# A change to a kernel

A Trainium2 kernel in Tile. Each change is traced through the code before it is run; then its result is given, and at the end why.

## The inputs

From the reference program:

~~~python
kernel_name = 'mk_adaln_d1_jaxref_r4_9b2dc8'
~~~

The reference program's inputs, by name, type and shape:

~~~text
L0_attn_x: float32 [4, 512, 512]
L0_attn_ln1_g: float32 [512]
L0_attn_ln1_b: float32 [512]
L0_attn_ln2_g: float32 [512]
L0_attn_ln2_b: float32 [512]
L0_attn_tm_decay: float32 [512]
L0_attn_tm_first: float32 [512]
L0_attn_tm_mk: float32 [1, 1, 512]
L0_attn_tm_mv: float32 [1, 1, 512]
L0_attn_tm_mr: float32 [1, 1, 512]
L0_attn_Wk: float32 [512, 512]
L0_attn_Wv: float32 [512, 512]
L0_attn_Wr: float32 [512, 512]
L0_attn_Wo: float32 [512, 512]
L0_attn_cm_mk: float32 [1, 1, 512]
L0_attn_cm_mr: float32 [1, 1, 512]
L0_attn_Wkey: float32 [2048, 512]
L0_attn_Wval: float32 [512, 2048]
L0_attn_Wcr: float32 [512, 512]
L0_ffn_Wsh_up: float32 [2, 512, 256]
L0_ffn_Wsh_down: float32 [2, 256, 512]
L0_ffn_Wrt_up: float32 [16, 512, 256]
L0_ffn_Wrt_down: float32 [16, 256, 512]
L0_ffn_W_router: float32 [512, 16]
L0_c: float32 [4, 512]
L0_wmod: float32 [512, 3072]
~~~

## The kernel

This version passes the check below. Parts that the changes do not touch are left out, as marked.

~~~python
from contextlib import ExitStack
import concourse.bass as bass
import concourse.tile as tile
from concourse import mybir
from concourse.masks import make_identity
from concourse._compat import with_exitstack
F32 = mybir.dt.float32
I32 = mybir.dt.int32
AF = mybir.ActivationFunctionType
ALU = mybir.AluOpType
AX = mybir.AxisListType
P = 128
B, T, H = 4, 512, 512
NT = T // P
NK = H // P
FF = 4 * H
NF = FF // P
NG = FF // H
D = 256
ND = D // P
E_SH, E_RT = 2, 16
# ... lines 22 to 34 stand in the diff
(SA, CA, GA, SB, CB, GB) = range(6)
@with_exitstack
def adaln_block(
    ctx: ExitStack,
    tc: tile.TileContext,
    x: bass.AP,
    c_t: bass.AP,
    w_mod: bass.AP,
    vecs: bass.AP,
    wk_t: bass.AP,
    wv_t: bass.AP,
    wr_t: bass.AP,
    wo_t: bass.AP,
    wkey_t: bass.AP,
    wval_t: bass.AP,
    wcr_t: bass.AP,
    sh_up: bass.AP,
    sh_down: bass.AP,
    rt_up: bass.AP,
    rt_down: bass.AP,
    w_router: bass.AP,
    out: bass.AP,
):
    tc_guard = tc.manual_schedule(engines={getattr(mybir.EngineType, e) for e in ("PE", "DVE", "Activation", "Pool", "SP")})
    ctx.enter_context(tc_guard)
    nc = tc.nc
    SMALL = dict(allow_small_or_imprecise_dtypes=True)
    const = ctx.enter_context(tc.tile_pool(name="const", bufs=1))
    wpool = ctx.enter_context(tc.tile_pool(name="w", bufs=8))
    tpool = ctx.enter_context(tc.tile_pool(name="t", bufs=N_ROW_TILES))
    stat = ctx.enter_context(tc.tile_pool(name="stat", bufs=8))
    dram = ctx.enter_context(tc.tile_pool(name="dram", bufs=1, space=bass.MemoryType.DRAM))
# ... lines 67 to 73 stand in the diff
    def load_w(src, name, parts=1):
        w = w_tile(name)
        n = NK // parts
        rows = src.rearrange("(k p) o -> p k o", p=P)
        for i in range(parts):
            nc.sync.dma_start(w[:, i * n : (i + 1) * n, :], rows[:, i * n : (i + 1) * n, :])
        return w
    def load_mod(i, parts=1):
        return load_w(w_mod[:, i * H : (i + 1) * H], f"wmod_{i}", parts)
    def load_x(b, t, name):
        xt = row_tile(name)
        nc.sync.dma_start(xt, x[b, t * P : (t + 1) * P, :])
        return xt
    cs = const.tile([P, NK, B], F32, tag="cs", name="cs")
    nc.sync.dma_start(cs, c_t)
    vec = const.tile([P, 10, NK], F32, tag="vec", name="vec")
# ... lines 90 to 96 left out
    ident = const.tile([P, P], F32, tag="ident", name="ident")
    make_identity(nc, ident)
    minus_half = const.tile([P, 1], F32, tag="mhalf", name="minus_half")
    nc.gpsimd.memset(minus_half, -0.5)
    ones = const.tile([P, H], F32, tag="ones", name="ones")
    nc.gpsimd.memset(ones, 1.0)
    cs_wide = const.tile([P, NK, 32], F32, tag="cs_wide", name="cs_wide")
    nc.gpsimd.memset(cs_wide, 0.0)
    csig = const.tile([P, NK, B], F32, tag="csig", name="csig")
# ... lines 106 to 108 left out
    warm = bank("ps_warm", "acc")
    for i in range(N_WARM):
        nc.tensor.matmul(warm, ident, ones, start=(i == 0), stop=(i == N_WARM - 1))
    mod_d = dram.tile([6, B, H], F32, tag="mod", name="mod_d")
    def mod_products(rows):
        ps = bank(f"ps_mod_{rows[0]}", "acc")
        for k in range(NK):
            for j, i in enumerate(rows):
                nc.tensor.matmul(
# ... lines 118 to 122 left out
                    tile_position=(0, 32 * j),
                )
        return ps
    def mod_rows(rows, ps):
        row = row_tile(f"row_{rows[0]}")
        n_gates = sum(i in (GA, GB) for i in rows)
        if n_gates:
            at = slice(0, 32 * n_gates)
# ... lines 131 to 134 left out
        for j, i in enumerate(rows):
            at = slice(32 * j, 32 * j + B)
# ... lines 137 to 141 left out
    def spread(i, b):
        t = row_tile(f"mod_{i}_{b}")
        nc.sync.dma_start(t, mod_d[i, b : b + 1, :].broadcast_to([P, H]))
        return t
    def spread_first(i):
        ps = bank(f"ps_first_{i}", "ps")
# ... lines 148 to 176 left out
        nc.scalar.activation(n, src, AF.Identity, scale=rstd, bias=nm)
        return n
    def turned(xn, k, name, tag):
        ps = bank(f"ps_t_{name}_{k}", tag)
# ... lines 181 to 185 left out
        nc.scalar.activation(hT, ps, AF.Identity, scale=vec[:, gain, k : k + 1], bias=vec[:, bias, k : k + 1])
# ... lines 187 to 189 left out
        nc.scalar.activation(t, hT, AF.Copy, scale=vec[:, m, k : k + 1])
# ... lines 191 to 209 left out
    def mix_steps(xn, gain, bias, mixes, out, name, tag):
        ps = turned(xn, 0, name, tag)
        late = []
        yield
        for k in range(NK):
            ready, late = late, []
# ... lines 216 to 227 left out
    def time_front(b):
        xt = x1s[b]
# ... lines 230 to 254 left out
        yield from mix_steps(xn, LN1_G, LN1_B, (MK, MV, MR), time_mixes[b], f"ln1_{b}", "acc")
    def channel_front(b, tag):
        xt = x1s[b]
        s, xn = {}, {}
        for half in (0, 2, 4):
# ... lines 260 to 298 left out
        nc.scalar.activation(e2, ps_k, AF.Relu, scale=-1.0, bias=over[:, 1, m : m + 1])
        nc.scalar.activation(e1, ps_k, AF.Relu, bias=over[:, 0, m : m + 1])
        nc.scalar.activation(e2, e2, AF.Exp, scale=-1.0)
        nc.scalar.activation(e1, e1, AF.Exp, scale=-1.0)
        nc.scalar.activation(e1, e1, AF.Copy, scale=0.0)
# ... lines 304 to 312 left out
        nc.scalar.activation(er, ps_r, AF.Exp, scale=-1.0)
# ... lines 314 to 320 left out
        ps = bank(f"ps_k_{b}_{m}")
# ... lines 322 to 327 left out
        ps = bank(f"ps_v_{b}_{m}", tag)
# ... lines 329 to 334 left out
        ps = bank(f"ps_r_{b}_{m}")
# ... lines 336 to 346 left out
    def time_first():
        b = 0
        rws[b] = []
        xt = x1s[b]
# ... lines 351 to 392 left out
        rows = (GA, GB, CB, SB)
        ps = mod_products(rows)
# ... lines 395 to 415 left out
    def load_keys(b, p):
        lo = wpool.tile([P, 4, H], F32, tag="w", name=f"keys_{b}_{p}_lo")
        hi = wpool.tile([P, 4, H], F32, tag="w", name=f"keys_{b}_{p}_hi")
        blocks = [lo[:, i, :] for i in range(4)] + [hi[:, i, :] for i in range(3)]
        keys[b, p] = [t.rearrange("p (k f) -> p k f", k=NK // 2) for t in blocks]
        if b == 0:
            for i, f, h in ((A11, 0, 0), (A12, 0, 1), (S3, 1, 0), (A22, 1, 1)):
                at = f * (FF // 2) + p * HT
                rows = wkey_t[h * HT : (h + 1) * HT, at : at + HT]
# ... lines 425 to 436 left out
    def keep_keys(p):
        lo, hi = loaded.pop(p)
# ... lines 439 to 443 left out
    def load_quarter(b, q):
# ... lines 445 to 447 left out
        else:
            i, j = divmod(q, 2)
            rows = wval_t[i * (FF // 2) : (i + 1) * (FF // 2), j * HT : (j + 1) * HT]
            nc.sync.dma_start(w, rows.rearrange("(k p) o -> p k o", p=P))
        return w
    def value_sums():
        def load(n):
            t = [row_tile(f"wsum_{n}_{q}", (P, 2, HT)) for q in range(4)]
            for q in range(4):
                i, j = divmod(q, 2)
                at = i * (FF // 2) + n * 2 * P
                rows = wval_t[at : at + 2 * P, j * HT : (j + 1) * HT]
                nc.sync.dma_start(t[q], rows.rearrange("(k p) o -> p k o", p=P))
            return t
        def store(n, t):
            at = slice(n * 2 * HT, (n + 1) * 2 * HT)
# ... lines 464 to 481 left out
    def front_and_sums():
        sums = value_sums()
        next(sums)
        for i, _ in enumerate(channel_front(0, "acc")):
# ... lines 486 to 488 left out
        drain(gate_terms(0))
        yield
        drain(sums)
# ... lines 492 to 498 left out
    def channel_mix(b):
# ... lines 500 to 529 left out
        def gate(i, j, v, out):
            nc.scalar.activation(out, v, AF.Sigmoid)
            both = out.rearrange("p (t o) -> p t o", t=2)
            row = ga[:, None, j * HT : (j + 1) * HT].broadcast_to([P, 2, HT])
# ... lines 534 to 538 left out
        X = bank(f"ps_gx_{b}", "acc")
        gate_product(X, left["A11"], gate_block(0, 0), True)
        g1 = copied("g1", X)
# ... lines 542 to 597 left out
        for p in range(N_PAIR):
            k = keys.pop((b, p))
            X = bank(f"ps_kx_{b}_{p}", "acc")
# ... lines 601 to 633 left out
        def product(q, acts, ps, fresh, done=None, mid=None):
            w = quarters.pop((b, q))
            for half in range(2):
# ... lines 637 to 652 left out
                if done is not None:
# ... lines 654 to 657 left out
        def result(i, j, part):
            sr = srs[i, j]
            nc.vector.tensor_mul(sr, sr, part)
# ... lines 661 to 663 left out
        X = bank(f"ps_x_{b}", "acc")
        get(2)
        yield from product(Q11, a11, X, True, minus(a11, a21, a11), late)
        c1 = copied("c1", X)
        Y = bank(f"ps_y_{b}", "acc")
        get(3)
        yield from product(T2, a11, Y, True)
        u2 = row_tile(f"u2_{b}")
        nc.vector.tensor_add(u2, c1, Y)
        Z = bank(f"ps_z_{b}", "acc")
# ... lines 674 to 678 left out
        yield from product(Q21, a12, X, False, minus(a12, a12, a11))
        result(0, 0, X)
        get(6)
        yield from product(T3, a21, Y, False)
        nc.vector.tensor_add(c5, c5, Y)
        result(1, 1, c5)
        if b + 1 < B:
            load_keys(b + 1, 0)
            gas[b + 1] = spread(GA, b + 1)
        yield from product(Q22, a12, Z, False)
        nc.vector.tensor_add(u2, u2, Z)
        result(0, 1, u2)
        yield from product(T4, a22, Y, False)
# ... lines 692 to 710 stand in the diff
    def table(name, n=NT):
        return stat.tile([P, n, E_RT], F32, tag=name, name=name, bufs=1)
    def channel_back(b):
        last = b == B - 1
        cb, sb = spread(CB, b), spread(SB, b)
        xt = x1s[b]
        s, xn = {}, {}
        def pause(n):
            for _ in range(n if last else 0):
                yield
        def m(t):
            xn[t] = row_tile(f"h3r_{b}_{t}")
            modulated(xn[t], xt[t], s[t], cb, sb)
# ... lines 724 to 726 left out
        def chunk(k, ps):
            h = row_tile(f"h3_{b}_{k}", (P, T))
            if last and k % 2:
                nc.vector.tensor_copy(h, ps)
            else:
                nc.scalar.activation(h, ps, AF.Copy)
            h3s[b].append(h)
        for t in range(NT):
            s[t] = statistics(xt[t], f"ln3_{b}_{t}")
# ... lines 736 to 743 left out
        if not last:
            yield
        if last:
            pss = [bank(f"ps_t_ln3_{b}_{k}", "acc") for k in range(NK)]
            for t in range(NT):
                for k in range(NK):
                    nc.tensor.transpose(pss[k][:, t * P : (t + 1) * P], xn[t][:, k * P : (k + 1) * P], ident)
# ... lines 751 to 755 left out
        else:
            for half in (0, 2):
                pss = [turned(xn, k, f"ln3_{b}", "ps") for k in (half, half + 1)]
# ... lines 759 to 762 left out
        ps = bank(f"ps_l_{b}")
# ... lines 764 to 775 left out
        wide = [P, NT, E_RT]
        tiles = slice(b * NT, (b + 1) * NT)
        def widened(t):
            return t[:, :, None].broadcast_to(wide)
        def each(t):
            return t[:, None, :].broadcast_to(wide)
        logits = table("logits")
        nc.vector.tensor_reduce(
            logits,
            ps_l.rearrange("p (t k e) -> p t k e", t=NT, k=NK)[:, :, :, :E_RT].rearrange("p t k e -> p t e k"),
            AX.X,
            ALU.add,
        )
        red, total, probs = small("red", NT), small("total", NT), table("probs")
        nc.vector.tensor_reduce(red, logits, AX.X, ALU.max)
        nc.vector.tensor_tensor(probs, logits, widened(red), ALU.subtract)
        nc.scalar.activation(probs, probs, AF.Exp)
        yield
        nc.vector.tensor_reduce(total, probs, AX.X, ALU.add)
        nc.vector.reciprocal(total, total)
        nc.vector.tensor_tensor(probs, probs, widened(total), ALU.mult)
        for i in range(TOP):
            top, pick = gates[:, i, tiles], picks[i][:, tiles, :]
            nc.vector.tensor_reduce(top, probs, AX.X, ALU.max)
            nc.vector.tensor_tensor(pick, probs, widened(top), ALU.is_equal)
            nc.vector.tensor_tensor(pick, pick, each(order), ALU.mult)
            rank = small("rank", NT)
            nc.vector.tensor_reduce(rank, pick, AX.X, ALU.max)
            nc.vector.tensor_tensor(pick, pick, widened(rank), ALU.is_equal)
            if i == 0:
                nc.vector.scalar_tensor_tensor(probs, pick, -2.0, probs, ALU.mult, ALU.add)
        both = table("both")
        nc.vector.tensor_add(both, picks[0][:, tiles, :], picks[1][:, tiles, :])
        yield
        yield from pause(1)
        ps_n = bank(f"ps_n_{b}")
        W = NT * E_RT
        for j, mat in enumerate((ones[:, :P], ahead)):
            nc.tensor.matmul(ps_n[:, j * W : (j + 1) * W], mat, both.rearrange("p t e -> p (t e)"), start=True, stop=True)
        yield
# ... lines 816 to 866 stand in the diff
            for t in range(NT):
                n = b * NT + t
                nc.vector.tensor_scalar(
                    at_row[i][:, t, :], ramp, row_of[:, i, t : t + 1], number[:, n : n + 1], ALU.is_equal, ALU.mult
                )
# ... lines 872 to 897 stand in the diff
                        stop=(i == TOP - 1 and t == NT - 1),
# ... lines 899 to 943 stand in the diff
        wd = w[:, NK * D :].rearrange("p (k h) -> p k h", k=ND)
        return wu, wd
    def load_shared(e):
        wu, wd = expert_tile(f"wsh_{e}")
        nc.sync.dma_start(wu, sh_up[e].rearrange("(k p) d -> p k d", p=P))
        nc.sync.dma_start(wd, sh_down[e].rearrange("(k p) h -> p k h", p=P))
        return wu, wd
    def shared_up(b, halves=False):
        mids[b] = []
        for wu, _ in shared:
            for m in range(ND):
                ps = bank(f"ps_up_sh_{b}_{len(mids[b])}")
                for k in range(NK):
                    nc.tensor.matmul(
                        ps, wu[:, k, m * P : (m + 1) * P], h3s[b][k], start=(k == 0), stop=(k == NK - 1)
                    )
                    if halves and k % 2:
                        yield
                act = row_tile(f"mid_{b}_{len(mids[b])}", (P, T))
                nc.scalar.activation(act, ps, AF.Gelu)
                mids[b].append(act)
                if not halves:
                    yield
        h3s[b] = None
    def down_products(b, t, ps, js):
        for j in js:
            nc.tensor.matmul(
                ps,
                mids[b][j][:, t * P : (t + 1) * P],
                shared[j // ND][1][:, j % ND, :],
# ... lines 974 to 976 left out
    def scaled_onto(b, t, part):
        add = row_tile(f"add_{b}_{t}")
        nc.vector.tensor_mul(add, part, gbs[b])
        nc.vector.tensor_add(x1s[b][t], x1s[b][t], add)
    def down_bank(b, t):
        return bank(f"ps_down_sh_{b}_{t}", "acc")
    def shared_down(b, halves=False):
        for t in range(NT):
            ps = down_bank(b, t)
            if halves:
                down_products(b, t, ps, (0, 1))
                yield
                down_products(b, t, ps, (2, 3))
                yield
            else:
                down_products(b, t, ps, range(4))
# ... lines 993 to 1015 stand in the diff
            nc.tensor.transpose(ps[:, k * P : (k + 1) * P], xg[:, k * P : (k + 1) * P], ident)
        xt = row_tile(f"xt_{s}", (P, NK, P))
        nc.vector.tensor_copy(xt.rearrange("p k t -> p (k t)"), ps)
        return s, xt, wu, wd
    def up(s, xt, wu, wd):
        ps = bank(f"ps_up_{s}")
        for k in range(NK):
            nc.tensor.matmul(ps[:, :D], xt[:, k, :], wu[:, k, :], start=(k == 0), stop=(k == NK - 1))
        act = row_tile(f"act_{s}", (P, D))
        nc.scalar.activation(act, ps[:, :D], AF.Gelu)
        return s, act, wd
    def turn_mid(s, act, wd):
        ps = bank(f"ps_at_{s}", "acc")
        for j in range(ND):
            nc.tensor.transpose(ps[:, j * P : (j + 1) * P], act[:, j * P : (j + 1) * P], ident)
        at = row_tile(f"at_{s}", (P, ND, P))
        nc.vector.tensor_copy(at.rearrange("p k t -> p (k t)"), ps[:, : ND * P])
        return s, at, wd
    def down(s, at, wd):
        ps = bank(f"ps_down_{s}", "acc")
        for j in range(ND):
            nc.tensor.matmul(ps, at[:, j, :], wd[:, j, :], start=(j == 0), stop=(j == ND - 1))
# ... lines 1038 to 1057 stand in the diff
        got[b, t] = []
        for c in range(TOP):
            y = row_tile(f"y_{c}_{n}")
# ... lines 1061 to 1080 stand in the diff
        nc.sync.dma_start(out[b, t * P : (t + 1) * P, :], x1s[b][t])
    def weave(main, back, plan=()):
        plan = iter(plan)
        for _ in main:
            for _ in range(next(plan, 1)):
                next(back, None)
    def drain(back):
        for _ in back:
            pass
    def chained(*parts):
        for p in parts:
            yield from p()
    inv = const.tile([P, 5, NK], F32, tag="inv", name="inv")
    nc.vector.tensor_scalar(inv, vec[:, MK : CR + 1, :], -1.0, 1.0, ALU.mult, ALU.add)
    over = const.tile([P, 2, NK], F32, tag="over", name="over")
    nc.vector.tensor_scalar(over[:, 0, :], vec[:, FIRST, :], -NEG, None, ALU.add)
    nc.vector.tensor_scalar(over[:, 1, :], vec[:, FIRST, :], -1.0, NEG, ALU.mult, ALU.add)
    first = time_first()
    next(first)
    order = const.tile([P, E_RT], F32, tag="order", name="order")
    nc.gpsimd.iota(order, pattern=[[-1, E_RT]], base=E_RT, channel_multiplier=0, **SMALL)
    ramp = const.tile([P, P], F32, tag="ramp", name="ramp")
    nc.gpsimd.iota(ramp, pattern=[[1, P]], base=0, channel_multiplier=0, **SMALL)
# ... lines 1104 to 1111 stand in the diff
    )
    square = [P, E_RT, E_RT]
    upto = const.tile(square, F32, tag="upto", name="upto")
    nc.gpsimd.affine_select(
        upto,
        ones[:, 0:1, None].broadcast_to(square),
        pattern=[[1, E_RT], [-1, E_RT]],
        base=0,
        channel_multiplier=0,
        compare_op=ALU.is_ge,
        fill=0.0,
    )
    router = const.tile([P, NK, 32], F32, tag="router", name="router")
    nc.gpsimd.memset(router, 0.0)
    back = time_front(1)
    for _ in range(4):
        next(back)
    weave(first, back, (1, 1, 1, 1, 0, 0, 0))
    drain(back)
    for b in range(1, B):
        if b + 1 < B:
            back = chained(lambda: time_front(b + 1))
        else:
# ... lines 1135 to 1137 left out
            gas[0] = spread(GA, 0)
        weave(time_mix(b), back, (2, 2, 1, 2) if b == 1 else ())
        drain(back)
    nc.sync.dma_start(router[:, :, :E_RT], w_router.rearrange("(k p) e -> p k e", p=P))
    for b in range(B):
        parts = []
        if b + 1 < B:
            parts.append(lambda: channel_front(b + 1, "ps"))
        if b >= 1:
            parts.append(lambda: channel_back(b - 1))
        if b + 1 < B:
            parts.append(lambda: gate_terms(b + 1))
        back = chained(*parts)
# ... lines 1151 to 1204 stand in the diff
        for j in range(4):
            nc.tensor.matmul(
                ps[:, :HT],
                mids[B - 1][j][:, (NT - 1) * P :],
                shared[j // ND][1][:, j % ND, at],
                start=(j == 0),
                stop=(j == 3),
            )
        add = row_tile(f"add_last_{at.start}", (P, HT))
        nc.vector.tensor_mul(add, ps[:, :HT], gbs[B - 1][:, at])
        nc.vector.tensor_add(last[:, at], last[:, at], add)
        nc.sync.dma_start(out[B - 1, (NT - 1) * P :, at], last[:, at])
_VECS = ["ln1_g", "ln1_b", "ln2_g", "ln2_b", "tm_first", "tm_mk", "tm_mv", "tm_mr", "cm_mk", "cm_mr"]
def kernel(**inputs):
# ... lines 1219 to 1225 left out
    laid = {
# ... lines 1227 to 1230 left out
        "wk_t": a["L0_attn_Wk"].T,
        "wv_t": a["L0_attn_Wv"].T,
        "wr_t": a["L0_attn_Wr"].T,
        "wo_t": a["L0_attn_Wo"].T,
        "wkey_t": a["L0_attn_Wkey"].T,
        "wval_t": a["L0_attn_Wval"].T,
        "wcr_t": a["L0_attn_Wcr"].T,
        "sh_up": a["L0_ffn_Wsh_up"],
        "sh_down": a["L0_ffn_Wsh_down"],
        "rt_up": a["L0_ffn_Wrt_up"],
        "rt_down": a["L0_ffn_Wrt_down"],
# ... lines 1242 to 1244 left out
    arrays, args = {}, []
    for name, v in laid.items():
# ... lines 1247 to 1249 left out
        args.append(nc.dram_tensor(f"in_{name}_dram", v.shape, dt, kind="ExternalInput").ap())
    args.append(nc.dram_tensor("out_0_dram", (B, T, H), F32, kind="ExternalOutput").ap())
# ... lines 1252 to 1255 left out
~~~

## The check

Each version is built for the chip and then run in the instruction-level simulator with its race detector on. The run must end, and the outputs must be finite and agree with the reference within bounds. A version can fail by a data race, a semaphore race, a deadlock, NaN or inf, wrong values, a read of memory that it has not written, or a refusal by the build. The simulator fills memory that was never written with NaN and refuses most reads of bytes that still belong to an earlier tile. Tile gives a tile its slot at its first write; tiles of one tag take their slots in the order in which the code first writes them, while other ready work may be reordered; a deadlock over slots is found when the kernel is built.

## Change 1, to the kernel above

~~~diff
--- before.py
+++ after.py
@@ -22,13 +22,16 @@
 TOP = 2
 N = B * T
 NTT = B * NT
-N_SLOT = (TOP * N - E_RT) // P + E_RT
-ROWS = N_SLOT * P
-N_FIRST = 41
-N_SURE = TOP * (B - 1) * T // P
+PAIR = 2 * P
+SURE = PAIR + 32
+N_SURE = 2 * E_RT + E_RT * 32 // P
+N_LIST = N_SURE + E_RT
+N_OVER = TOP * -(-(N - SURE) // P)
+ROWS = (N_SURE + 1) * P
 EPS = 1e-5
 N_ROW_TILES = 64
 N_WARM = 6
+N_OWN = 16
 AHEAD = 3
 NEG = -1e38
 (LN1_G, LN1_B, LN2_G, LN2_B, FIRST, MK, MV, MR, CK, CR) = range(10)
@@ -67,7 +70,13 @@
     psum = ctx.enter_context(tc.tile_pool(name="psum", bufs=4, space=bass.MemoryType.PSUM))
     def bank(name, tag="ps"):
         return psum.tile([P, 512], F32, tag=tag, name=name)
+    own = []
     def row_tile(name, shape=(P, H)):
+        if own:
+            t = own[0]
+            own.append(own.pop(0))
+            t = t[: shape[0], : shape[1] * (shape[2] if len(shape) > 2 else 1)]
+            return t.rearrange("p (a b) -> p a b", b=shape[2]) if len(shape) > 2 else t
         return tpool.tile(list(shape), F32, tag="t", name=name)
     def w_tile(name):
         return wpool.tile([P, NK, H], F32, tag="w", name=name)
@@ -692,19 +701,18 @@
         nc.vector.tensor_add(c1, c1, Y)
         result(1, 0, c1)
         channel_mixes[b] = None
-    def slots_by(b):
-        return (TOP * (b + 1) * T - E_RT) // P + E_RT
     gates = const.tile([P, TOP, NTT], F32, tag="gates", name="gates")
     picks = [const.tile([P, NTT, E_RT], F32, tag=f"pick_{i}", name=f"pick_{i}") for i in range(TOP)]
     sums = const.tile([P, NTT + 1, E_RT], F32, tag="sums", name="sums")
-    begun = const.tile([P, B + 1, E_RT], F32, tag="begun", name="begun")
-    base = const.tile([P, B + 1], F32, tag="base", name="base")
-    off_last = const.tile([P, E_RT], F32, tag="off_last", name="off_last")
+    places = const.tile([P, NTT, E_RT], F32, tag="places", name="places")
+    to_row = const.tile([P, 3, E_RT], F32, tag="to_row", name="to_row")
     pos_i = const.tile([P, TOP, NTT], I32, tag="pos_i", name="pos_i")
-    token_sum = const.tile([N_SLOT, P], F32, tag="token_sum", name="token_sum")
-    token = const.tile([P, N_SLOT], I32, tag="token", name="token")
-    behind = const.tile([1, N_SLOT], F32, tag="behind", name="behind")
-    expert = [const.tile([1, n], I32, tag=f"expert_{n}", name=f"expert_{n}") for n in (N_SURE, N_SLOT)]
+    token_sum = const.tile([N_LIST, P], F32, tag="token_sum", name="token_sum")
+    token = const.tile([P, N_LIST], I32, tag="token", name="token")
+    over_list = const.tile([P, E_RT], F32, tag="over_list", name="over_list")
+    over_token = const.tile([P, 1], I32, tag="over_token", name="over_token")
+    over_expert = const.tile([1, 1], I32, tag="over_expert", name="over_expert")
+    extra = const.tile([P, E_RT], F32, tag="extra", name="extra")
     used = const.tile([1, 1], I32, tag="used", name="used")
     def small(name, n, dtype=F32):
         return stat.tile([P, n], dtype, tag=name, name=name, bufs=1)
@@ -816,51 +824,38 @@
         for t in range(NT):
             n = b * NT + t
             nc.vector.tensor_add(sums[:, n + 1, :], sums[:, n, :], ps_n[:, t * E_RT : (t + 1) * E_RT])
-        place = table("place")
+        place = places[:, tiles, :]
         nc.vector.tensor_tensor(
             place, sums[:, tiles, :], ps_n[:, W:].rearrange("p (t e) -> p t e", e=E_RT)[:, :NT], ALU.add
         )
-        fill, fill_i = small("fill", E_RT), small("fill_i", E_RT, I32)
-        nc.vector.tensor_scalar(fill, sums[:, (b + 1) * NT, :], float(P - 1), None, ALU.add)
-        nc.vector.tensor_copy(fill_i, fill)
-        nc.vector.tensor_scalar(fill_i, fill_i, 7, None, ALU.arith_shift_right)
-        nc.vector.tensor_copy(begun[:, b + 1, :], fill_i)
-        new, ends, off = small("new", E_RT), small("ends", E_RT), small("off", E_RT)
-        nc.vector.tensor_sub(new, begun[:, b + 1, :], begun[:, b, :])
-        sq = row_tile(f"sq_{b}", (P, E_RT, E_RT))
-        nc.vector.tensor_tensor(sq, upto, new[:, None, :].broadcast_to([P, E_RT, E_RT]), ALU.mult)
-        nc.vector.tensor_reduce(ends, sq, AX.X, ALU.add)
-        nc.vector.scalar_tensor_tensor(off, ends, base[:, b : b + 1], begun[:, b + 1, :], ALU.add, ALU.subtract)
-        if b == 0:
-            nc.vector.scalar_tensor_tensor(place, each(off), float(P), place, ALU.mult, ALU.add)
-            nc.vector.tensor_copy(off_last, off)
-        else:
-            step, ge = small("step", E_RT), table("ge")
-            nc.vector.tensor_sub(step, off, off_last)
-            nc.vector.tensor_tensor(ge, place, each(begun_rows[b]), ALU.is_ge)
-            nc.vector.tensor_tensor(ge, ge, each(step), ALU.mult)
-            nc.vector.tensor_tensor(ge, ge, each(off_last), ALU.add)
-            nc.vector.scalar_tensor_tensor(place, ge, float(P), place, ALU.mult, ALU.add)
+        row, ge = table("row"), table("ge")
+        nc.vector.tensor_tensor(row, place, each(to_row[:, 0, :]), ALU.add)
+        for i, bound in ((1, PAIR), (2, SURE)):
+            nc.vector.scalar_tensor_tensor(ge, place, float(bound), each(to_row[:, i, :]), ALU.is_ge, ALU.mult)
+            nc.vector.tensor_tensor(row, row, ge, ALU.add)
+        nc.vector.tensor_scalar(ge, place, float(SURE + P), float(4 * N_LIST * P), ALU.is_ge, ALU.mult)
+        nc.vector.tensor_tensor(row, row, ge, ALU.add)
         if not last:
             yield
         pos = stat.tile([P, TOP, NT], F32, tag="pos", name=f"pos_{b}", bufs=1)
         for i in range(TOP):
-            nc.vector.tensor_tensor(probs, picks[i][:, tiles, :], place, ALU.mult)
+            nc.vector.tensor_tensor(probs, picks[i][:, tiles, :], row, ALU.mult)
             nc.vector.tensor_reduce(pos[:, i, :], probs, AX.X, ALU.add)
         part = stat.tile([P, TOP, NT], I32, tag="part", name=f"part_{b}", bufs=1)
         slot_of, row_of = (stat.tile([P, TOP, NT], F32, tag=n, name=f"{n}_{b}", bufs=1) for n in ("slot_of", "row_of"))
-        nc.vector.tensor_copy(pos_i[:, :, tiles], pos)
-        nc.vector.tensor_scalar(part, pos_i[:, :, tiles], 7, None, ALU.arith_shift_right)
+        whole = pos_i[:, :, tiles]
+        nc.vector.tensor_copy(whole, pos)
+        nc.vector.tensor_scalar(part, whole, 7, None, ALU.arith_shift_right)
         nc.vector.tensor_copy(slot_of, part)
-        nc.vector.tensor_scalar(part, pos_i[:, :, tiles], P - 1, None, ALU.bitwise_and)
+        nc.vector.tensor_scalar(part, whole, P - 1, None, ALU.bitwise_and)
         nc.vector.tensor_copy(row_of, part)
-        at_slot = row_tile(f"at_slot_{b}", (P, TOP, NT, N_SLOT))
+        at_slot = row_tile(f"at_slot_{b}", (P, TOP, NT, N_LIST))
         at_row = [row_tile(f"at_row_{b}_{i}", (P, NT, P)) for i in range(TOP)]
         for i in range(TOP):
-            shape = [P, NT, N_SLOT]
+            shape = [P, NT, N_LIST]
             nc.vector.tensor_tensor(
                 at_slot[:, i],
-                ramp[:, None, :N_SLOT].broadcast_to(shape),
+                ramp[:, None, :N_LIST].broadcast_to(shape),
                 slot_of[:, i, :, None].broadcast_to(shape),
                 ALU.is_equal,
             )
@@ -872,26 +867,27 @@
         yield
         if last:
             ps = bank(f"ps_rows_{b}")
-            nc.tensor.matmul(ps[:, :N_SLOT], token_sum, ident[:N_SLOT, :N_SLOT], start=True, stop=False)
+            nc.tensor.matmul(ps[:, :N_LIST], token_sum, ident[:N_LIST, :N_LIST], start=True, stop=False)
         yield from pause(3)
         if last:
             for i in range(TOP):
                 for t in range(NT):
                     nc.tensor.matmul(
-                        ps[:, :N_SLOT],
+                        ps[:, :N_LIST],
                         at_row[i][:, t, :],
                         at_slot[:, i, t, :],
                         start=False,
                         stop=(i == TOP - 1 and t == NT - 1),
                     )
-            nc.vector.tensor_copy(token, ps[:, :N_SLOT])
+            nc.vector.tensor_copy(token, ps[:, :N_LIST])
+            nc.vector.tensor_copy(over_list, ps[:, N_SURE:N_LIST])
             yield
         else:
             ps = bank(f"ps_rows_{b}")
             for i in range(TOP):
                 for t in range(NT):
                     nc.tensor.matmul(
-                        ps[:N_SLOT, :P],
+                        ps[:N_LIST, :P],
                         at_slot[:, i, t, :],
                         at_row[i][:, t, :],
                         start=(i == 0 and t == 0),
@@ -899,45 +895,34 @@
                     )
             yield
             if b == 0:
-                nc.vector.tensor_copy(token_sum, ps[:N_SLOT, :P])
+                nc.vector.tensor_copy(token_sum, ps[:N_LIST, :P])
             else:
-                nc.vector.tensor_add(token_sum, ps[:N_SLOT, :P], token_sum)
-        nc.vector.tensor_scalar(ends[0:1, :], ends[0:1, :], base[0:1, b : b + 1], None, ALU.add)
-        half = N_SLOT // 2 + 1
-        tab, count = row_tile(f"behind_{b}", (1, half, E_RT)), row_tile(f"count_{b}", (1, N_SLOT))
-        for lo in (0, half):
-            hi = min(lo + half, N_SLOT)
-            shape = [1, hi - lo, E_RT]
-            nc.vector.tensor_tensor(
-                tab[:, : hi - lo],
-                ends[0:1, None, :].broadcast_to(shape),
-                ramp[0:1, lo:hi, None].broadcast_to(shape),
-                ALU.is_le,
-            )
-            nc.vector.tensor_reduce((count if b else behind)[:, lo:hi], tab[:, : hi - lo], AX.X, ALU.add)
-        if b:
-            nc.vector.tensor_add(behind, behind, count)
-        if b >= B - 2:
-            e = expert[b - (B - 2)]
-            nc.vector.tensor_copy(e, behind[:, : e.shape[1]])
-            nc.vector.tensor_scalar(e, e, E_RT - 1, None, ALU.bitwise_and)
-        if last:
-            nc.vector.tensor_copy(used, ends[0:1, E_RT - 1 : E_RT])
-        else:
-            nc.vector.tensor_reduce(base[:, b + 1 : b + 2], begun[:, b + 1, :], AX.X, ALU.add)
-            begun_rows[b + 1] = const.tile([P, E_RT], F32, tag=f"begun_rows_{b + 1}", name=f"begun_rows_{b + 1}")
-            nc.vector.tensor_scalar(begun_rows[b + 1], begun[:, b + 1, :], float(P), None, ALU.mult)
-            if b:
-                nc.vector.scalar_tensor_tensor(step, new, 0.0, step, ALU.is_gt, ALU.mult)
-                nc.vector.tensor_add(off_last, off_last, step)
-        yield
-    begun_rows = {}
+                nc.vector.tensor_add(token_sum, ps[:N_LIST, :P], token_sum)
+        nc.vector.tensor_scalar(row_of, row_of, float(N_SURE * P), None, ALU.add)
+        nc.vector.tensor_tensor(pos, pos, row_of, ALU.min)
+        nc.vector.tensor_copy(whole, pos)
+        yield
+    def over_tables():
+        cnt, first, hot = small("cnt", E_RT), small("first", 1), small("hot", E_RT)
+        cnt_i = small("cnt_i", E_RT, I32)
+        nc.vector.tensor_scalar(cnt, sums[:, NTT, :], -float(SURE), 0.0, ALU.add, ALU.max)
+        nc.vector.scalar_tensor_tensor(hot, cnt, 0.0, order, ALU.is_gt, ALU.mult)
+        nc.vector.tensor_reduce(first, hot, AX.X, ALU.max)
+        nc.vector.tensor_tensor(hot, hot, first.broadcast_to([P, E_RT]), ALU.is_equal)
+        nc.vector.tensor_tensor(hot, hot, over_list, ALU.mult)
+        nc.vector.tensor_scalar(first, first, -1.0, float(E_RT), ALU.mult, ALU.add)
+        nc.vector.tensor_scalar(first, first, float(E_RT - 1), None, ALU.min)
+        nc.vector.tensor_copy(over_expert, first[0:1, :])
+        nc.vector.tensor_reduce(first, hot, AX.X, ALU.add)
+        nc.vector.tensor_copy(over_token, first)
+        nc.vector.tensor_scalar(cnt, cnt, float(P - 1), None, ALU.add)
+        nc.vector.tensor_copy(cnt_i, cnt)
+        nc.vector.tensor_scalar(cnt_i, cnt_i, 7, None, ALU.arith_shift_right)
+        nc.vector.tensor_copy(extra, cnt_i)
+        nc.vector.tensor_reduce(first, extra, AX.X, ALU.add)
+        nc.vector.tensor_copy(used, first[0:1, :])
     y_d = dram.tile([ROWS, H], F32, tag="y_d", name="y_d")
-    def clear_rest():
-        zero = row_tile("zero")
-        nc.gpsimd.memset(zero, 0.0)
-        for s in range(N_FIRST, N_SLOT):
-            nc.sync.dma_start(y_d[s * P : (s + 1) * P, :], zero)
+    over_d = dram.tile([N_OVER * P, H], F32, tag="over_d", name="over_d")
     def expert_tile(name):
         w = wpool.tile([P, NK * D + ND * H], F32, tag="w", name=name)
         wu = w[:, : NK * D].rearrange("p (k d) -> p k d", k=NK)
@@ -993,23 +978,97 @@
             scaled_onto(b, t, ps)
             if not halves:
                 yield
-    def fetch_weights(s):
-        e = nc.sync.value_load(expert[s >= N_SURE][0:1, s : s + 1], min_val=0, max_val=E_RT - 1)
+    def load_expert(e):
+        wu, wd = expert_tile(f"wrt_{e}")
+        nc.sync.dma_start(wu, rt_up[e].rearrange("(k p) d -> p k d", p=P))
+        nc.sync.dma_start(wd, rt_down[e].rearrange("(k p) h -> p k h", p=P))
+        return wu, wd
+    def fetch_weights(s, expert):
+        e = nc.sync.value_load(expert, min_val=0, max_val=E_RT - 1)
         wu, wd = expert_tile(f"wrt_{s}")
         nc.sync.dma_start(wu, rt_up[bass.ds(e, 1)].rearrange("o (k p) d -> p (o k) d", p=P))
         nc.sync.dma_start(wd, rt_down[bass.ds(e, 1)].rearrange("o (k p) h -> p (o k) h", p=P))
         return wu, wd
-    def fetch_rows(s):
+    def fetch_rows(s, tokens):
         xg = row_tile(f"xg_{s}")
         nc.gpsimd.indirect_dma_start(
             out=xg,
             out_offset=None,
             in_=h3_d,
-            in_offset=bass.IndirectOffsetOnAxis(ap=token[:, s : s + 1], axis=0),
+            in_offset=bass.IndirectOffsetOnAxis(ap=tokens, axis=0),
         )
         return xg
-    def fetch(s):
-        return (fetch_rows(s), *fetch_weights(s))
+    rows, wrt = {}, {}
+    xts, acts, xt_rest, act_rest = {}, {}, {}, {}
+    def fetch_pair(e):
+        for q in range(2):
+            rows[e, q] = fetch_rows(2 * e + q, token[:, 2 * e + q : 2 * e + q + 1])
+        if e % 4 == 0:
+            s = 2 * E_RT + e // 4
+            rows[e // 4] = fetch_rows(s, token[:, s : s + 1])
+    def turn_rest(g):
+        xg = rows.pop(g)
+        ps = bank(f"ps_xr_{g}")
+        for k in range(NK):
+            nc.tensor.transpose(ps[:, k * P : (k + 1) * P], xg[:, k * P : (k + 1) * P], ident)
+        xt_rest[g] = row_tile(f"xr_{g}", (P, NK, P))
+        nc.vector.tensor_copy(xt_rest[g].rearrange("p k t -> p (k t)"), ps)
+        act_rest[g] = row_tile(f"ar_{g}", (P, ND, 4, 32))
+    def turn_pair(e):
+        xg = [rows.pop((e, q)) for q in range(2)]
+        pss = [bank(f"ps_xt_{e}_{h}") for h in range(2)]
+        xts[e] = [row_tile(f"xt_{e}_{k}", (P, SURE)) for k in range(NK)]
+        for k in range(NK):
+            at = pss[k // 2][:, (k % 2) * PAIR : (k % 2 + 1) * PAIR]
+            for q in range(2):
+                nc.tensor.transpose(at[:, q * P : (q + 1) * P], xg[q][:, k * P : (k + 1) * P], ident)
+            nc.vector.tensor_copy(xts[e][k][:, :PAIR], at)
+        if e % 4 == 0:
+            turn_rest(e // 4)
+        for k in range(NK):
+            nc.vector.tensor_copy(xts[e][k][:, PAIR:], xt_rest[e // 4][:, k, (e % 4) * 32 : (e % 4 + 1) * 32])
+    def up_pair(e):
+        xt = xts.pop(e)
+        acts[e] = row_tile(f"ap_{e}", (P, ND, PAIR))
+        for m in range(ND):
+            ps = bank(f"ps_up_{e}_{m}")
+            for k in range(NK):
+                nc.tensor.matmul(
+                    ps[:, :SURE], wrt[e][0][:, k, m * P : (m + 1) * P], xt[k], start=(k == 0), stop=(k == NK - 1)
+                )
+            nc.scalar.activation(acts[e][:, m, :], ps[:, :PAIR], AF.Gelu)
+            nc.scalar.activation(act_rest[e // 4][:, m, e % 4, :], ps[:, PAIR:SURE], AF.Gelu)
+    def down_pair(e):
+        act = acts.pop(e)
+        for q in range(2):
+            ps = bank(f"ps_down_{e}_{q}", "acc")
+            for m in range(ND):
+                nc.tensor.matmul(
+                    ps, act[:, m, q * P : (q + 1) * P], wrt[e][1][:, m, :], start=(m == 0), stop=(m == ND - 1)
+                )
+            y = row_tile(f"y_{e}_{q}")
+            if q:
+                nc.vector.tensor_copy(y, ps)
+            else:
+                nc.scalar.activation(y, ps, AF.Copy)
+            keep(2 * e + q, y)
+        if e % 4 == 3:
+            down_rest(e // 4)
+    def down_rest(g):
+        ps = bank(f"ps_down_r_{g}", "acc")
+        for m in range(ND):
+            for j in range(4):
+                nc.tensor.matmul(
+                    ps[32 * j : 32 * (j + 1), :],
+                    act_rest[g][:, m, j, :],
+                    wrt[4 * g + j][1][:, m, :],
+                    start=(m == 0),
+                    stop=(m == ND - 1),
+                    tile_position=(0, 32 * j),
+                )
+        y = row_tile(f"y_r_{g}")
+        nc.scalar.activation(y, ps, AF.Copy)
+        keep(2 * E_RT + g, y)
     def turn(s, xg, wu, wd):
         ps = bank(f"ps_xt_{s}")
         for k in range(NK):
@@ -1038,20 +1097,101 @@
         y = row_tile(f"y_{s}")
         nc.scalar.activation(y, ps, AF.Copy)
         return s, y
-    def keep(s, y):
-        nc.sync.dma_start(y_d[s * P : (s + 1) * P, :], y)
-    def slots(lo, hi, ready=None):
-        steps = [turn, up, turn_mid, down, keep]
+    def keep(s, y, into=y_d):
+        nc.sync.dma_start(into[s * P : (s + 1) * P, :], y)
+    def general():
+        own.extend([row_tile(f"own_{i}") for i in range(N_OWN)])
+        sq, ends, off = row_tile("sq", (P, E_RT, E_RT)), small("ends", E_RT), small("off", E_RT)
+        nc.vector.tensor_tensor(sq, upto, extra[:, None, :].broadcast_to([P, E_RT, E_RT]), ALU.mult)
+        nc.vector.tensor_reduce(ends, sq, AX.X, ALU.add)
+        nc.vector.tensor_sub(off, ends, extra)
+        nc.vector.tensor_scalar(off, off, float(P), -float(SURE), ALU.mult, ALU.add)
+        wide = [P, NTT, E_RT]
+        there, work = row_tile("there", wide), row_tile("work", wide)
+        nc.vector.tensor_tensor(there, places, off[:, None, :].broadcast_to(wide), ALU.add)
+        at = const.tile([P, TOP, NTT], I32, tag="over_at", name="over_at")
+        over_gates = const.tile([P, TOP, NTT], F32, tag="over_gates", name="over_gates")
+        ps = bank("ps_over")
+        token_g = const.tile([P, N_OVER], I32, tag="token_g", name="token_g")
+        for i in range(TOP):
+            v = row_tile(f"v_{i}", (P, 3, NTT))
+            over, place, slot = (v[:, n, :] for n in range(3))
+            whole = row_tile(f"whole_{i}", (P, 2, NTT)).bitcast(I32)
+            nc.vector.tensor_tensor(work, picks[i], places, ALU.mult)
+            nc.vector.tensor_reduce(over, work, AX.X, ALU.add)
+            nc.vector.tensor_scalar(over, over, float(SURE), None, ALU.is_ge)
+            nc.vector.tensor_tensor(work, picks[i], there, ALU.mult)
+            nc.vector.tensor_reduce(place, work, AX.X, ALU.add)
+            nc.vector.tensor_tensor(place, place, over, ALU.mult)
+            nc.vector.tensor_copy(at[:, i, :], place)
+            nc.vector.tensor_tensor(over_gates[:, i, :], gates[:, i, :], over, ALU.mult)
+            nc.vector.tensor_tensor(gates[:, i, :], gates[:, i, :], over_gates[:, i, :], ALU.subtract)
+            nc.vector.tensor_copy(whole[:, 0, :], place)
+            nc.vector.tensor_scalar(whole[:, 1, :], whole[:, 0, :], 7, None, ALU.arith_shift_right)
+            nc.vector.tensor_copy(slot, whole[:, 1, :])
+            nc.vector.tensor_scalar(whole[:, 1, :], whole[:, 0, :], P - 1, None, ALU.bitwise_and)
+            nc.vector.tensor_copy(place, whole[:, 1, :])
+            nc.vector.tensor_scalar(slot, slot, 1.0, None, ALU.add)
+            nc.vector.tensor_tensor(slot, slot, over, ALU.mult)
+            nc.vector.tensor_scalar(slot, slot, -1.0, None, ALU.add)
+            shape = [P, NTT, N_OVER]
+            at_slot = row_tile(f"over_slot_{i}", shape)
+            nc.vector.tensor_tensor(
+                at_slot,
+                ramp[:, None, :N_OVER].broadcast_to(shape),
+                slot[:, :, None].broadcast_to(shape),
+                ALU.is_equal,
+            )
+            for n in range(NTT):
+                if n % NT == 0:
+                    at_row = row_tile(f"over_row_{i}_{n}", (P, NT, P))
+                nc.vector.tensor_scalar(
+                    at_row[:, n % NT, :], ramp, place[:, n : n + 1], number[:, n : n + 1], ALU.is_equal, ALU.mult
+                )
+                nc.tensor.matmul(
+                    ps[:, :N_OVER],
+                    at_row[:, n % NT, :],
+                    at_slot[:, n, :],
+                    start=(i == 0 and n == 0),
+                    stop=(i == TOP - 1 and n == NTT - 1),
+                )
+        nc.vector.tensor_copy(token_g, ps[:, :N_OVER])
+        shape = [1, N_OVER, E_RT]
+        tab, behind = row_tile("tab", shape), row_tile("behind", (1, N_OVER))
+        expert = const.tile([1, N_OVER], I32, tag="expert", name="expert")
+        nc.vector.tensor_tensor(
+            tab, ends[0:1, None, :].broadcast_to(shape), ramp[0:1, :N_OVER, None].broadcast_to(shape), ALU.is_le
+        )
+        nc.vector.tensor_reduce(behind, tab, AX.X, ALU.add)
+        nc.vector.tensor_scalar(behind, behind, float(E_RT - 1), None, ALU.min)
+        nc.vector.tensor_copy(expert, behind)
+        def fetch(s):
+            name = N_SURE + 1 + s
+            return s, fetch_rows(name, token_g[:, s : s + 1]), *fetch_weights(name, expert[0:1, s : s + 1])
+        steps = [turn, up, turn_mid, down, lambda s, y: keep(s, y, over_d)]
         flight = [None] * len(steps)
-        ready = ready or [fetch(s) for s in range(lo, lo + AHEAD)]
-        for s in range(lo, hi + len(steps) - 1):
-            args = (s, *ready.pop(0)) if s < hi else None
+        ready = [fetch(s) for s in range(AHEAD)]
+        for s in range(N_OVER + len(steps) - 1):
+            args = ready.pop(0) if s < N_OVER else None
             for i, step in enumerate(steps):
                 done = step(*args) if args is not None else None
                 args, flight[i] = flight[i], done
-            if s + AHEAD < hi:
+            if s + AHEAD < N_OVER:
                 ready.append(fetch(s + AHEAD))
-            yield s
+        for b in range(B):
+            for t in range(NT):
+                for i in range(TOP):
+                    n = b * NT + t
+                    y = row_tile(f"over_y_{i}_{n}")
+                    nc.gpsimd.indirect_dma_start(
+                        out=y,
+                        out_offset=None,
+                        in_=over_d,
+                        in_offset=bass.IndirectOffsetOnAxis(ap=at[:, i, n : n + 1], axis=0),
+                    )
+                    nc.vector.tensor_scalar(y, y, over_gates[:, i, n : n + 1], None, ALU.mult)
+                    scaled_onto(b, t, y)
+        own.clear()
     got = {}
     def gather(b, t):
         n = b * NT + t
@@ -1061,20 +1201,23 @@
             nc.gpsimd.indirect_dma_start(
                 out=y,
                 out_offset=None,
-                in_=y_d[: slots_by(b) * P, :],
+                in_=y_d,
                 in_offset=bass.IndirectOffsetOnAxis(ap=pos_i[:, c, n : n + 1], axis=0),
             )
             got[b, t].append(y)
     def gates_of(b, t):
         n = b * NT + t
         return [gates[:, c, n : n + 1] for c in range(TOP)]
-    def routed(b, t, engine=None):
+    def routed_and(b, t, ps):
         g0, g1 = gates_of(b, t)
         y0, y1 = got.pop((b, t))
-        if engine is nc.vector:
-            nc.vector.tensor_scalar(y1, y1, g1, None, ALU.mult)
-        else:
-            nc.scalar.activation(y1, y1, AF.Copy, scale=g1)
+        nc.vector.scalar_tensor_tensor(y0, y0, g0, ps, ALU.mult, ALU.add)
+        nc.vector.scalar_tensor_tensor(y0, y1, g1, y0, ALU.mult, ALU.add)
+        scaled_onto(b, t, y0)
+    def routed(b, t):
+        g0, g1 = gates_of(b, t)
+        y0, y1 = got.pop((b, t))
+        nc.scalar.activation(y1, y1, AF.Copy, scale=g1)
         nc.vector.scalar_tensor_tensor(y0, y0, g0, y1, ALU.mult, ALU.add)
         scaled_onto(b, t, y0)
     def store_out(b, t):
@@ -1104,8 +1247,10 @@
     number = const.tile([P, NTT], F32, tag="number", name="number")
     nc.gpsimd.iota(number, pattern=[[P, NTT]], base=0, channel_multiplier=1, **SMALL)
     nc.gpsimd.memset(sums[:, 0, :], 0.0)
-    nc.gpsimd.memset(begun[:, 0, :], 0.0)
-    nc.gpsimd.memset(base[:, 0:1], 0.0)
+    for i, (step, start) in enumerate(
+        ((PAIR, 0), (32 - PAIR, 2 * E_RT * P - PAIR), (P - 32, (N_SURE - 2 * E_RT) * P - 32))
+    ):
+        nc.gpsimd.iota(to_row[:, i, :], pattern=[[step, E_RT]], base=start, channel_multiplier=0, **SMALL)
     ahead = const.tile([P, P], F32, tag="ahead", name="ahead")
     nc.gpsimd.affine_select(
         ahead, ones[:, :P], pattern=[[1, P]], base=0, channel_multiplier=-1, compare_op=ALU.is_gt, fill=0.0
@@ -1151,54 +1296,73 @@
         plan = {0: [1] * 3 + [0] * 16, B - 1: [1] * 4 + [0, 0, 1] * 4}
         weave(channel_mix(b), back, plan.get(b, ()))
         drain(back)
-        if b == 0:
-            clear_rest()
     shared = [load_shared(e) for e in range(E_SH)]
-    gbs = [spread(GB, b) for b in range(B)]
+    gbs = [spread(GB, b) for b in range(1)]
     mids = [None] * B
-    weights = [fetch_weights(s) for s in range(AHEAD)]
+    wrt = {e: load_expert(e) for e in range(6)}
     cover = [(shared_up, 0), (shared_up, 1), (shared_down, 0)]
     back = channel_back(B - 1)
     weave(chained(*[lambda f=f, b=b: f(b, True) for f, b in cover]), back)
     drain(back)
-    ready = [(fetch_rows(s), *weights[s]) for s in range(AHEAD)]
-    groups = chained(lambda: shared_down(1), lambda: shared_up(2))
-    last_ups = shared_up(B - 1)
-    at = [slots_by(b) + 5 for b in range(B - 1)]
-    for s in slots(0, N_FIRST, ready):
-        if s >= slots_by(0) - 1 and (s - slots_by(0)) % 2:
-            next(groups, None)
-        for b in range(B - 2):
-            if 0 <= s - at[b] < NT:
-                gather(b, s - at[b])
-            if 0 <= s - at[b] - 2 < NT:
-                routed(b, s - at[b] - 2)
-            if 0 <= s - at[b] - 3 < NT:
-                store_out(b, s - at[b] - 3)
-        if s >= slots_by(B - 2) + 4:
-            for t in range(2):
-                gather(B - 2, 2 * (s - slots_by(B - 2) - 4) + t)
-        if s >= N_FIRST:
+    for e in range(2):
+        fetch_pair(e)
+    between, last_ups = shared_up(2), shared_up(3)
+    turn_pair(0)
+    next(between)
+    for e in range(E_RT):
+        if e + 2 < E_RT:
+            fetch_pair(e + 2)
+        if e + 1 < E_RT:
+            turn_pair(e + 1)
+        else:
+            single = turn(N_SURE, fetch_rows(N_SURE, over_token), *over_weights)
+        up_pair(e)
+        if e == 1:
+            over_tables()
+        next(between, None)
+        if e:
+            down_pair(e - 1)
+        if e % 4 == 0 and e:
+            for n in range(e + 2, min(e + 6, E_RT)):
+                wrt[n] = load_expert(n)
+            if e + 6 > E_RT:
+                over_weights = fetch_weights(N_SURE, over_expert)
+                gbs += [spread(GB, b) for b in range(1, B)]
+    single = up(*single)
+    next(last_ups)
+    down_pair(E_RT - 1)
+    single = turn_mid(*single)
+    next(last_ups)
+    keep(*down(*single))
+    n_used = nc.values_load(used[0:1, 0:1], min_val=0, max_val=N_OVER)
+    with tc.If(n_used > 1):
+        general()
+    tiles = [(b, t) for b in range(B) for t in range(NT)]
+    for bt in tiles[:4]:
+        gather(*bt)
+    ahead_of = iter(tiles[4:])
+    for t in range(NT):
+        if t < 2:
             next(last_ups)
-    drain(groups)
-    drain(last_ups)
-    for t in range(NT // 2):
-        routed(B - 2, t, nc.vector)
-    n_used = nc.values_load(used[0:1, 0:1], min_val=0, max_val=N_SLOT)
-    with tc.If(n_used > N_FIRST):
-        drain(slots(N_FIRST, N_SLOT))
-    for t in range(NT):
-        gather(B - 1, t)
-    rest = [(B - 2, t) for t in range(NT // 2, NT)] + [(B - 1, t) for t in range(NT)]
-    routed(*rest.pop(0))
-    for n in range(2 * NT - 1):
-        b, t = B - 2 + n // NT, n % NT
+        if t:
+            routed(0, t - 1)
+            store_out(0, t - 1)
+            gather(*next(ahead_of))
+    for n in range(3 * NT - 1):
+        b, t = 1 + n // NT, n % NT
         ps = down_bank(b, t)
         down_products(b, t, ps, range(4))
-        scaled_onto(b, t, ps)
+        if n == 0:
+            routed(0, NT - 1)
+            store_out(0, NT - 1)
+            gather(*next(ahead_of))
+        routed_and(b, t, ps)
         store_out(b, t)
-        if rest:
-            routed(*rest.pop(0))
+        for bt in ahead_of:
+            gather(*bt)
+            break
+        if n == 3 * NT - 3:
+            routed(B - 1, NT - 1)
     last = x1s[B - 1][NT - 1]
     for at in (slice(0, HT), slice(HT, H)):
         ps = bank(f"ps_last_{at.start}", "acc")
~~~

### Trace

1. Hunks in order.
- Constants: `PAIR`=256, `SURE`=288, `N_SURE`=32+4=36, `N_LIST`=52, `N_OVER`=2·14=28, `ROWS`=37·128=4736, `N_OWN`=16.
- `row_tile`: a ring `own` while that list is non-empty.
- Const tiles: `begun`, `base`, `off_last`, `behind`, `expert` go; `places`, `to_row`, `over_list`, `over_token`, `over_expert`, `extra` come.
- `channel_back`: a fixed row map, list width 52, `pos_i` clamped; `over_tables` new; `clear_rest` gone; `over_d` new.
- Experts: `fetch_pair`, `turn_pair`, `up_pair`, `down_pair`, `down_rest` (tags t, ps, acc, w), then `general` inside `tc.If`.
- `gather` reads all of `y_d`; `routed_and` new; `to_row` iotas; the last phase rewritten.

2. Row map. `to_row` holds 256e; −224e+3840; 96e+480.
- Place 0: row 256e. Place 256: 256+256e−224e+3840 = 4096+32e, so list slot 32+e//4, offset 32(e%4). Place 288: 4608+128e, slot 36+e.
- Place ≥416 adds 4·52·128=26624, so `slot_of` ≥208 and no ramp entry below 52 matches.
- Rest reader: `xt_rest[e // 4][:, k, (e % 4) * 32 : ...]` reads the same offsets.

The map and its readers agree.

3. Does the clamp corrupt sure rows? `row_of + 4608` then `min`: pos below 4608 stays, and pos ≥4608 becomes 4608+(pos&127), inside slot 36. Highest index is 4735 against `ROWS`=4736. The in-place edit of `row_of` follows the `at_row` instructions that read it on DVE, and Tile orders that write after those reads. Closed.

4. Are all rows of `y_d` written before `gather`, with `clear_rest` gone? `keep(2 * e + q, y)` covers 0..31, `keep(2 * E_RT + g, y)` covers 32..35, and `keep(*down(*single))` has s=36. That is 37 slots, all in program order before the first gather, on a tracked DRAM tile.

5. List matmuls. For b=0..2 the output is `ps[:52, :128]`; for the last, `token_sum` [52,128] with `ident[:52,:52]` opens the group with start, and eight products add to 128×52. `token` takes 52 columns and `over_list` columns 36..51. Empty positions give token 0, a valid row of `h3_d`. `at_slot` needs 2·4·52=416 floats of 512. These shapes hold.

6. `over_tables` at e=1. `order` is 16−e, so `first` picks the lowest expert over 288. With none over, `first`=0, every `hot` is 1, `over_list` is all zero, so the token is 0 and the expert min(16,15)=15. `sums[:, NTT, :]` was written by b=3, already drained. `extra`=(cnt+127)>>7; `used`>1 enters `general`, and one over slot is exactly what `single` handles. `over_expert` exists before its `value_load` at e=12.

7. Weight slots, tag w, 8. Shared 2 + experts 0..5 = 8.
- e=4: `down_pair(3)` calls `down_rest(0)`, the last read of 0..3; then 6..9 load.
- e=8: 4..7 end and 10..13 load.
- e=12: 8..11 end, then 14, 15 and `over_weights` take three.

`up_pair(6)`, `up_pair(10)` and `up_pair(14)` come two trips after their loads. No slot is awaited from a later reader.

8. Row slots, tag t, 64. At e=2: x1s 16, one gb, h3s for batches 2 and 3 8, mids 4+3; that is 32. Moving: rows 4+1, xts 8, xt_rest 1, act_rest 1, acts 2, y 2 gives about 51. At e=12 the three new gbs meet h3s of only one batch. At the If: 16+4+4+4+4+2=34, plus 16 own is 50. Under the in-order schedule the suspected slot deadlock does not form.

9. PSUM. `turn_pair` holds two ps banks and `turn_rest` a third, of four. Does a transpose of k=1 meet the DVE copy of k=0 in one bank? Tile serializes a same-bank pair of two engines. `ps[:, :SURE]` is 288 columns of 512.

`down_rest` opens four groups in one bank at partitions 0, 32, 64 and 96, interleaved by m. The Trainium skill's PSUM page states that the first matmul's clear reaches the bank over the quadrants written, and that groups in different quadrants are independent. Each j owns one quadrant, so m=1 still accumulates.

10. `act_rest[g]`: expert e writes `[:, m, e % 4, :]`; four trips fill it before `down_rest`, called at e=4, 8, 12 and after the loop for e=15. `turn_rest(1)` at e=3 creates another key. `rows` has tuple keys for pairs and integers for rests, so none collide.

11. `general`. Ring: sq 0, there 1, work 2; i=0 takes v 3, whole 4, slot 5, rows 6..9; i=1 takes 10, 11, 12, 13..15 and 0. `there` and `work` survive both trips; `tab` then reuses 1. In the slot loop each trip takes five tiles; a prefetched xg is read after about ten further allocations, under 16. Largest views are 448 floats. Reuse is of tracked tiles, so it is ordered. Non-over tokens gather row 0 with gate 0, and all 28 `over_d` slots are written. Two experts at 2048 need 14+14=28, the bound. `gates` loses the over part, so the later `y_d` gather adds finite data times 0.

12. Tail. Gathers 0..3 first, 4..6 at t=1..3, 7 and 8 at n=0, then 8+n up to 15 at n=7. Trip n reads tile 4+n; n=9 calls `routed(B - 1, NT - 1)`, tile 15, before `last` is read. `last_ups` gets four steps, filling mids[3] before n=8. Batch 0's shared part was in `cover`. `routed_and` has one PSUM operand, `ps`; the PSUM page allows one tensor input from there. `gbs` reaches four before the If.

13. Space. Tag sizes of w and t are unchanged, 192 KiB. Const grows about 0.8 KiB net: `places` 1024 bytes and general's 480 against `begun`, the expert tables and `begun_rows`. Stat is about even. Some stat tiles are in left-out lines, so the total cannot be formed.

14. Operand forms: `over_token` and `over_expert` are passed whole rather than sliced; other calls pass whole tiles to DMA and matmul. The iotas write SBUF from Pool, legal. Tile names repeat (`y_0_0`), as `probs` already repeats for every batch.

15. Weighing: no step leads to a failure. The riskiest new access is the gather over the whole of `y_d` without clearing, closed by `keep(*down(*single))` completing slot 36 and by the `min` clamp. Residual risk is SBUF space and builder handling of whole-tile offsets. The forecast is that it passes.

Verdict before the run: it passes the check (chance of passing: 82 in 100).

### Result

The version deadlocked.

~~~text
DeadlockException: Deadlock detected!
Tile wrt_37_5991 (needed by I-5845, BassTileConditionalBlock from kernel.py::1338) is waiting for a slot of tag 'w' of pool 'w' (bufs=8); only 2 of that tag's slots are held (by wsh_0_4398, wsh_1_4401), but this control-flow block can't start until as many are free as its body uses.
If the tiles on a line above must be live at the same time, raise bufs= for their tag or give some of them another tag.
  line 1416, in kernel: with _tile.TileContext(nc) as tc:
~~~

## Trying a fix

The message says the `tc.If` block cannot start until tag `w` has as many free slots as its body uses. `wrt_37` is the body's first weight tile: `fetch(0)` names it `N_SURE + 1 + 0` = 37. `general` calls `expert_tile` `N_OVER` = 28 times, so the block likely asks for all 8 `bufs`. `wsh_0` and `wsh_1` hold 2, because `down_products` reads `shared` after the block. The remaining 6 never suffice, and no later release can come first. The old body fetched 47 - 41 = 6. The change lengthened the loop and gave only row tiles a ring. Step 7 stopped before the block. A repair must let the body use six slots: at `fetch(s + 3)`, slots s-2 to s+3 are live, since `down(s - 3)` precedes it. A ring does this without more SBUF.

~~~diff
--- before.py
+++ after.py
@@ -71,5 +71,5 @@
     def bank(name, tag="ps"):
         return psum.tile([P, 512], F32, tag=tag, name=name)
-    own = []
+    own, own_w = [], []
     def row_tile(name, shape=(P, H)):
         if own:
@@ -925,5 +925,9 @@
     over_d = dram.tile([N_OVER * P, H], F32, tag="over_d", name="over_d")
     def expert_tile(name):
-        w = wpool.tile([P, NK * D + ND * H], F32, tag="w", name=name)
+        if own_w:
+            w = own_w[0]
+            own_w.append(own_w.pop(0))
+        else:
+            w = wpool.tile([P, NK * D + ND * H], F32, tag="w", name=name)
         wu = w[:, : NK * D].rearrange("p (k d) -> p k d", k=NK)
         wd = w[:, NK * D :].rearrange("p (k h) -> p k h", k=ND)
@@ -1102,4 +1106,7 @@
     def general():
         own.extend([row_tile(f"own_{i}") for i in range(N_OWN)])
+        own_w.extend([expert_tile(f"own_w_{i}") [0] for i in range(0)])
+        for i in range(2 * AHEAD):
+            own_w.append(wpool.tile([P, NK * D + ND * H], F32, tag="w", name=f"own_w_{i}"))
         sq, ends, off = row_tile("sq", (P, E_RT, E_RT)), small("ends", E_RT), small("off", E_RT)
         nc.vector.tensor_tensor(sq, upto, extra[:, None, :].broadcast_to([P, E_RT, E_RT]), ALU.mult)
@@ -1193,4 +1200,5 @@
                     scaled_onto(b, t, y)
         own.clear()
+        own_w.clear()
     got = {}
     def gather(b, t):
~~~

The body now allocates six weight tiles; with the two shared tiles that is exactly 8. Slot s+6 rewrites the tile of slot s only after `down(s)` in program order, and Tile orders that reuse. Rows need 16 slots beside about 34 held, and PSUM banks are released before the block. No SBUF is added. The remaining risk is a race, a wrong value or a builder refusal that the deadlock hid, since nothing was simulated before. Chance of passing: 77 in 100.

The patched version passed the check.

The run confirms that the build accepts the block and that the check passes; the patched version was not run on a chip. The patch cures the fault and keeps `AHEAD` = 3 and all 28 slots. "A repair must let the body use six slots" is too strong: six is the ceiling beside the two shared tiles, and fewer would do with a shorter prefetch. The line with `range(0)` adds nothing and could go. Nothing printed shows whether the inputs make `n_used` exceed 1, so the pass need not mean that the body of the block was executed.

## Why change 1 failed

The rule comes from the message: this conditional block can't start until as many slots of tag `w` are free as its body uses. No figure for the demand is printed, and it need not equal the count of tiles. In the version that passes, the same body still makes 57 tiles of the PSUM tag `ps`, which has four slots. Before the change, the body's few fetches fitted beside `shared`.

On a chip. The build stops while the instructions are being ordered, so no program exists and nothing reaches a chip.

The trace in hindsight. The forecast was wrong. Step 7 counted tag `w` only for the main loop and stopped at `over_weights`: "No slot is awaited from a later reader." No step counted the `w` tiles made inside `general`, though step 11 walked its slot loop. Step 8 did total tag `t` at the If, "34, plus 16 own is 50", without asking why `own` exists. The printed code hints at it: `own.extend([row_tile(f"own_{i}") for i in range(N_OWN)])` takes the block's row tiles once at its head, while `expert_tile` had no such ring. The patched version gives it one.

Step 7's count for the main loop is right, 14, 15 and `over_weights` at e=12 included. Step 11's ring count holds too, but its sentence "Largest views are 448 floats" is false: `over_row` with shape `(P, NT, P)` and the `xg` tiles take 512 floats, which is exactly the size of a row tile, so nothing overflows.

To carry over. When a change puts tile allocations inside a Tile conditional block, look, per tag, for slots still held by tiles that are read after the block. Where there are such slots, a body that makes more tiles of that tag than `bufs` less those slots is a warning. A ring for one tag does not cover another.
